# A change to a kernel

A Trainium2 kernel in raw Bass. Each change is traced through the code before it is run; then its result is given, and at the end why.

## The inputs

From the reference program:

~~~python
kernel_name = 'mk_sandwich_d2_jaxref_r8_db4dc8'
~~~

The reference program's inputs, by name, type and shape:

~~~text
L0_attn_x: float32 [8, 512, 128]
L0_attn_wq: float32 [1024, 128]
L0_attn_bq: float32 [1024]
L0_attn_wk: float32 [1024, 128]
L0_attn_bk: float32 [1024]
L0_attn_wv: float32 [1024, 128]
L0_attn_bv: float32 [1024]
L0_attn_wo: float32 [128, 1024]
L0_attn_bo: float32 [128]
L0_ffn_gate_w: float32 [64, 128]
L0_ffn_gate_bias: float32 [64]
L0_ffn_eg_w: float32 [64, 64, 128]
L0_ffn_eu_w: float32 [64, 64, 128]
L0_ffn_ed_w: float32 [64, 128, 64]
L0_ffn_sg_w: float32 [128, 128]
L0_ffn_su_w: float32 [128, 128]
L0_ffn_sd_w: float32 [128, 128]
L1_attn_W_in: float32 [512, 128]
L1_attn_conv_w: float32 [256, 1, 4]
L1_attn_conv_b: float32 [256]
L1_attn_W_xproj: float32 [33, 256]
L1_attn_W_dt: float32 [256, 1]
L1_attn_b_dt: float32 [256]
L1_attn_A_log: float32 [256, 16]
L1_attn_D: float32 [256]
L1_attn_W_out: float32 [128, 256]
L1_ffn_Ws1: float32 [128, 64]
L1_ffn_Ws2: float32 [64, 128]
L1_ffn_W1: float32 [8, 128, 64]
L1_ffn_W2: float32 [8, 64, 128]
L1_ffn_Wr: float32 [128, 8]
~~~

## The kernel

This version passes the check below. Parts that the changes do not touch are left out, as marked.

~~~python
from contextlib import ExitStack
import concourse.bass as bass
from concourse import mybir
F32 = mybir.dt.float32
F32R = mybir.dt.float32r
ALU = mybir.AluOpType
ACT = mybir.ActivationFunctionType
AX = mybir.AxisListType
P = 128
NB = 8
S = 512
NT = S // P
D = 128
H = 16
DK = 64
NP = H // 2
E, G, TG, TK = 64, 8, 4, 6
NHID = 8
WUCH = 8
NJ = 1 + E // 2
DI, DS, DC = 256, 16, 4
NI = DI // P
E2 = 8
NJ2 = 1 + E2 // 2
# ... lines 25 to 27 left out
TAKEN = -3e38
# ... lines 29 to 34 left out
SMALL, NSMALL = columns([
    ("cos", S), ("sin", S), ("bqk", NP * 4), ("bv", NP), ("bo", 1),
    ("gbias", E), ("convw", NI * DC), ("convb", NI), ("wx", NI * 64), ("wdt", NI), ("bdt", NI),
    ("alog", NI * DS), ("dskip", NI), ("wout", NI * D)])
ONCE, NONCE = columns([("eye", P), ("mask", P), ("sel", 1024), ("pick", 33), ("gate", E), ("wr", E2)])
PART_OFF = [0, 512, 1024, 896]
PROB_OFF = [0, 128, 384, 768]
def layers_kernel(nc, x_in, small_in, once_in, wqk_in, wv_in, wo_in, wg_in, wu_in, wd_in, win_in, w1_in, w2_in, out):
    ctx = ExitStack()
    with ctx:
        def sb(name, shape, dt=F32):
            return ctx.enter_context(nc.sbuf_tensor(name, shape, dt))
        small = sb("small", [P, NSMALL])
        def sm(name):
            a, b = SMALL[name]
            return small[:, a:b]
        wv_h, wv_l = sb("wv_h", [P, H * DK], F32R), sb("wv_l", [P, H * DK], F32R)
        wo_h, wo_l = sb("wo_h", [P, NP, D], F32R), sb("wo_l", [P, NP, D], F32R)
        wg_h = sb("wg_h", [P, NJ * P], F32R)
        wu_h = sb("wu_h", [P, NJ * P], F32R)
        win_h, win_l = sb("win_h", [P, 2 * DI], F32R), sb("win_l", [P, 2 * DI], F32R)
        w1_h, w1_l = sb("w1_h", [P, NJ2 * P], F32R), sb("w1_l", [P, NJ2 * P], F32R)
        w2 = sb("w2", [P, NJ2, D])
        gate_h, gate_l = sb("gate_h", [P, E], F32R), sb("gate_l", [P, E], F32R)
        wr_h, wr_l = sb("wr_h", [P, E2], F32R), sb("wr_l", [P, E2], F32R)
        ident_r, mask_r = sb("ident_r", [P, P], F32R), sb("mask_r", [P, P], F32R)
        pick_r = sb("pick_r", [P, 33], F32R)
        sel_r = sb("sel_r", [P, 1024], F32R)
        negA = sb("negA", [P, NI * DS])
        half_neg = sb("half_neg", [P, NT])
        ident = ident_r[:, :].bitcast(F32)
        x0, xA, xB = (sb(n, [P, NT, D]) for n in ("x0", "xA", "xB"))
        class Lane:
            def __init__(lane, n, bank):
                lane.name, lane.bank = n, bank
                lane.xn = sb("xn_" + n, [P, NT, D])
                lane.yT = lane.xn[:, :, :].rearrange("p a b -> p (a b)")
                lane.xT_h, lane.xT_l = sb("xT_h_" + n, [P, S], F32R), sb("xT_l_" + n, [P, S], F32R)
                lane.stats, lane.mv = sb("stats_" + n, [P, NT, 6]), sb("mv_" + n, [P, NT, 2])
                lane.ve, lane.rstd = sb("ve_" + n, [P, NT]), sb("rstd_" + n, [P, NT])
        bk = [ctx.enter_context(nc.psum_tensor(f"bank{i}", [P, S], F32)) for i in range(8)]
# ... lines 76 to 78 left out
                  ("B", F32): sb("work_b", [P, WORKB]), ("B", F32R): sb("workr_b", [P, WORKBR], F32R)}
        sizes = {("A", F32): WORK, ("A", F32R): WORKR, ("B", F32): WORKB, ("B", F32R): WORKBR}
        at = {k: 0 for k in spaces}
        def piece(*dims, dt=F32, lane="A"):
            n = 1
            for d in dims:
                n *= d
            k = (lane, dt)
            assert at[k] + n <= sizes[k], (k, at[k], n)
            a = spaces[k][:, at[k]:at[k] + n]
            at[k] += n
            if len(dims) == 2:
                a = a.rearrange("p (a b) -> p a b", b=dims[1])
            if len(dims) == 3:
                a = a.rearrange("p (a b c) -> p a b c", b=dims[1], c=dims[2])
            return a
        def again(lane, f32=0, f32r=0):
            at[(lane, F32)], at[(lane, F32R)] = f32, f32r
        v = piece(NT, H * DK)
        wqk = piece(2, 2, 4 * P, dt=F32R)
        ropeA, ropeB = piece(S), piece(S)
        q_rot, k_rot = piece(2, S), piece(2, S)
        prob = piece(2, 1280)
        probT = piece(2, 1280)
        o_h, o_l = piece(S, dt=F32R), piece(S, dt=F32R)
        nmax, rsum, rinv = piece(8), piece(8), piece(8)
        again("A", 0, 2 * 2 * 4 * P)
        wd = piece(NJ, D)
        wg_l = piece(NJ * P, dt=F32R)
        wu_l = spaces[("A", F32R)][:, 0:2 * WUCH * P].rearrange("p (a b) -> p a b", b=WUCH * P)
        sg = piece(2, S)
        su = piece(S)
        hid = piece(NHID, S)
        sc = piece(NT, E)
        gm, gr = piece(NT, G + 4), piece(NT, G + 4)
        g8 = piece(NT, 8)
        gmask = piece(NT, G)
        ms, sr = piece(NT, E + 2), piece(NT, E + 2)
        s8 = piece(NT, 8)
        csum = piece(NT)
        comb = piece(NT, E)
        cs = piece(NT, P)
        combT = piece(S, dt=F32R)
        xin = piece(NI, S + DC - 1, lane="B")
        ca, cb, u, sz, xs, delta, du, dBu, Cs = (piece(NI, S, lane="B") for _ in range(9))
        y1 = laneB.yT
        bc_r = piece(S, dt=F32R, lane="B")
        Bs = spaces[("B", F32)][:, 0:NI * S].rearrange("p (a b) -> p a b", b=S)
        dA, hc, hs = xs, ca, cb
        again("B")
        r2, rp2, h2 = (piece(2, S, lane="B") for _ in range(3))
        lg = piece(NT, E2, lane="B")
        v8 = piece(NT, 8, lane="B")
        e2, gate2 = piece(NT, lane="B"), piece(NT, lane="B")
# ... lines 133 to 141 stand in the diff
        wqk_split = nc.dram_tensor("wqk_split", (NP, P, 2, 4 * P), F32, kind="Internal").ap()
# ... lines 143 to 228 stand in the diff
        names = """x_in_ wv_in x_out out_done pow_ask pow_done xn_ready_a xn_turned_a xT_h_done_a xT_l_done_a y_copied_a y_turned_a
            xn_ready_b xn_turned_b xT_h_done_b xT_l_done_b y_copied_b y_turned_b
            dve_seq act_seq wqk0 wqk1 wg_low_in wu_low_in wd_in_ v_made v_kept proj_made rope_terms rope_sum
            s_made max_done exp_done rinv_done norm_done pt_made pt_kept pv_made o_h_done o_l_done wo_made
            x0_used lg_made lg_exp comb_turned comb_ask combT_done g_made u_made silu_done u_kept act1_done c_made hid_done down_made
            xz_made xin_done sz_done conv_done u_done xp_made bc_done dt_made xs_done sp_exp sp_w1 sp_ln delta_done
            spread_made spread_kept dA_done dBu_done scan_done hc_done y_made y1_done y2_done out_made
            l2_made l2_exp l2_ask p2_ask p2_turned pT2_done up2_made relu_done p2_made h2_done down2_made""".split()
        sem = {n: ctx.enter_context(nc.semaphore(n)) for n in names}
        first, last_sem = sem[names[0]], sem[names[-1]]
        NU = NI * DS
        SLOTS = 3 * H
        SPREAD, DECAY, SCAN, READ, SUM = 7, 8, 9, 10, 11
        LC, LD = 6, 7
        B0 = 6
        NEXT = 31
        B_POWER, B_POWER2 = 0, B0 + 23
        WCH = 11
        def turn(A, B, out_dst, x_src=None, x_next=None):
            def rope_bank(n):
                return bk[(2, 3, 4, 1)[n]] if n < 4 else bk[4]
            def value_bank(n):
                return bk[(0, 6, 2, 3)[n % 4]]
            def score_bank(n, qb):
                return bk[(3 * n + (0, 0, 1, 2)[qb]) % 2], P if qb == 1 else 0
            with nc.Block() as block:
                @block.sync
                def _(sp):
                    if A:
                        if x_src is not None:
                            sp.dma_start(x0[:, :, :], x_src.rearrange("o (t p) d -> (o p) t d", p=P)).then_inc(sem["x_in_"], 16)
                        for p in range(NP):
                            if p >= 2:
                                sp.wait_ge(sem["proj_made"], 4 * (p - 1))
                            sp.dma_start(wqk[:, p % 2, :, :].bitcast(F32), wqk_split[p]).then_inc(sem[f"wqk{p % 2}"], 16)
                        def load_wu(c):
                            w = slice(c * WUCH * P, min((c + 1) * WUCH, NJ) * P)
                            if c >= 2:
# ... lines 267 to 272 stand in the diff
                        for c in range(NJ // WCH):
                            w = slice(c * WCH * P, (c + 1) * WCH * P)
                            sp.dma_start(wg_l[:, w].bitcast(F32), wg_low[:, w]).then_inc(sem["wg_low_in"], 16)
                            sp.wait_ge(sem["wg_low_in"], 16 * (c + 1))
                            sp.dma_start(wd[:, c * WCH:(c + 1) * WCH, :].rearrange(flat), wd_in[:, w]).then_inc(sem["wd_in_"], 16)
                            sp.wait_ge(sem["wd_in_"], 16 * (c + 1))
                            if c == 0:
                                sp.wait_ge(sem["wu_low_in"], 16)
                                load_wu(1)
                                if x_next is not None:
                                    if x_src is not None:
                                        sp.wait_ge(sem["x_in_"], 16)
                                    sp.wait_ge(sem["x0_used"], 1)
                                    sp.dma_start(x0[:, :, :], x_next.rearrange("o (t p) d -> (o p) t d", p=P)).then_inc(sem["x_in_"], 16)
                        for c in range(2, -(-NJ // WUCH)):
                            sp.wait_ge(sem["wu_low_in"], 16 * c)
                            load_wu(c)
                    if B:
                        sp.wait_ge(sem["x_out"], 1)
                        sp.dma_start(out_dst.rearrange("o (t p) d -> (o p) t d", p=P), xB[:, :, :]).then_inc(sem["out_done"], 16)
                        sp.wait_ge(sem["out_done"], 16)
                @block.tensor
                def _(pe):
# ... lines 296 to 300 left out
                    def turn_xn(L, k):
                        if L is laneA and x_src is None:
# ... lines 303 to 317 left out
                    def xz(i):
# ... lines 319 to 322 left out
                        c = slice(i * P, (i + 1) * P)
                        mm3(bk[(7, 5)[i % NI]][:, :], win_h[:, c], win_l[:, c], laneB.xT_h[:, :], laneB.xT_l[:, :])\
                            .then_inc(sem["xz_made"], 1)
                    def xproj():
                        wx = sm("wx").rearrange("p (i n) -> p i n", n=64)
# ... lines 328 to 332 left out
                    def spread_row(row):
                        return mm(bk[5][:, :], pick_r[:, row:row + 1].broadcast_to([P, P]), bc_r[:, :], start=True, stop=True)
# ... lines 335 to 358 left out
                    def out_proj():
                        pe.wait_ge(sem["y2_done"], NI)
                        wout = sm("wout").rearrange("p (i n) -> p i n", n=D)
# ... lines 362 to 364 left out
                    def logits2():
                        wait_xT(laneB, 1)
                        for t in range(NT):
                            tt = slice(t * P, (t + 1) * P)
                            last = mm3(bk[5][:, t * E2:(t + 1) * E2], laneB.xT_h[:, tt], laneB.xT_l[:, tt], wr_h[:, :], wr_l[:, :])
# ... lines 370 to 375 left out
                    def up2(j):
                        c = slice(j * P, (j + 1) * P)
# ... lines 378 to 381 left out
                        mm3(bk[3][:, :], w1_h[:, c], w1_l[:, c], laneB.xT_h[:, :], laneB.xT_l[:, :]).then_inc(sem["up2_made"], 1)
                        if j:
# ... lines 384 to 386 left out
                            mm(bk[5][:, :], sel_r[0:E2, (j - 1) * P:j * P], pT2[0:E2, :], start=True, stop=True)\
                                .then_inc(sem["p2_made"], 1)
                    def down2(j):
                        pe.wait_ge(sem["h2_done"], j + 1)
                        k = P if j else 64
                        mm(bk[7][:, :], w2[0:k, j, :], h2[0:k, j % 2, :], start=(j == 0), stop=(j == NJ2 - 1))\
                            .then_inc(sem["down2_made"], 1)
                    def step_b(t):
# ... lines 395 to 406 left out
                        for j in range(1, NJ2):
# ... lines 408 to 413 left out
                    def values(n):
# ... lines 415 to 419 left out
                        tt, cc = slice(t * P, (t + 1) * P), slice(hf * 512, hf * 512 + 512)
                        mm3(value_bank(n)[:, :], laneA.xT_h[:, tt], laneA.xT_l[:, tt], wv_h[:, cc], wv_l[:, cc]).then_inc(sem["v_made"], 1)
                    def project(p, kind):
# ... lines 423 to 427 left out
                        c = slice(kind * P, kind * P + P)
                        mm3(rope_bank(n)[:, :], wqk[:, p % 2, 0, c], wqk[:, p % 2, 1, c], laneA.xT_h[:, :], laneA.xT_l[:, :])\
                            .then_inc(sem["proj_made"], 1)
                    def scores(n, qb):
                        p, r = n // 2, slice(DK * (n % 2), DK * (n % 2) + DK)
# ... lines 433 to 438 left out
                        rows, N = slice(qb * P, (qb + 1) * P), P * (qb + 1)
# ... lines 440 to 442 left out
                        mm(o[:, qb * P:N], ident_r[:, :], mask_r[:, :], start=False, stop=True).then_inc(sem["s_made"], 1)
# ... lines 444 to 456 left out
                    def weigh(p, terms):
# ... lines 458 to 462 left out
                        for kb in range(NT):
                            N = S - kb * P
                            for j in range(2):
                                n = 2 * p + j
                                last = mm(bk[4][DK * j:DK * j + DK, kb * P:S], v[:, kb, n * DK:n * DK + DK],
# ... lines 468 to 470 left out
                    def project_out(p):
                        pe.wait_ge(sem["o_h_done"], p + 1)
                        pe.wait_ge(sem["o_l_done"], p + 1)
                        last = mm3(bk[6][:, :], wo_h[:, p, :], wo_l[:, p, :], o_h, o_l, start=(p == 0), stop=(p == NP - 1))
# ... lines 475 to 482 left out
                    def head(n):
                        pp = (n + 3) // 2
                        more = n % 2 == 1 and pp < NP
                        if n + 1 < H:
# ... lines 487 to 494 left out
                        if n % 2 == 0 and n:
                            weigh(n // 2 - 1, 4 * min(NP, n // 2 + 2))
                        if n + 1 < H:
# ... lines 498 to 511 left out
                    def expert_logits():
                        wait_xT(laneA, 1)
                        for t in range(NT):
                            tt = slice(t * P, (t + 1) * P)
                            last = mm3(bk[4][:, t * E:(t + 1) * E], laneA.xT_h[:, tt], laneA.xT_l[:, tt], gate_h[:, :], gate_l[:, :])
                        last.then_inc(sem["lg_made"], 1)
                    def down(j):
# ... lines 519 to 524 left out
                        mm(bk[6][:, :], wd[:, j, :], hid[:, j % NHID, :], start=(j == 0), stop=(j == NJ - 1)).then_inc(sem["down_made"], 1)
                    def gate_up(j):
                        c = slice(j * P, (j + 1) * P)
# ... lines 528 to 531 left out
                        mm3(bk[j % 2][:, :], wg_h[:, c], wg_l[:, c], laneA.xT_h[:, :], laneA.xT_l[:, :]).then_inc(sem["g_made"], 1)
# ... lines 533 to 536 left out
                        lo = slice(j % WUCH * P, (j % WUCH + 1) * P)
                        mm3(bk[2][:, :], wu_h[:, c], wu_l[:, j // WUCH % 2, lo], laneA.xT_h[:, :], laneA.xT_l[:, :]).then_inc(sem["u_made"], 1)
                    def weights(j):
# ... lines 540 to 548 left out
                        rows = slice(32 * g, 32 * g + 32)
                        mm(bk[4][:, :], sel_r[rows, 64 * el:64 * el + P], combT[rows, :], start=True, stop=True,
                           tile_position=(32 * g, 0)).then_inc(sem["c_made"], 1)
                    def experts(t):
                        if t < NJ:
                            gate_up(t)
                        if 1 <= t - LC < NJ:
                            weights(t - LC)
                        if 0 <= t - LD < NJ:
# ... lines 558 to 577 left out
                    for n in range(H):
# ... lines 579 to 583 left out
                    if A:
                        weigh(NP - 1, 4 * NP)
                        project_out(NP - 1)
# ... lines 587 to 594 left out
                    for j in range(NJ + LD):
# ... lines 596 to 599 left out
                def _(act):
                    ac = nc.scalar.activation
                    def keep_xT(L, k):
                        act.wait_ge(sem["xn_turned_" + L.name], k + 1)
                        ac(L.xT_h[:, :], L.bank[:, :], ACT.Copy).then_inc(sem["xT_h_done_" + L.name], 1)
                    def keep_xin():
                        for i in range(NI):
                            act.wait_ge(sem["xz_made"], i + 1)
                            ac(xin[:, i, DC - 1:], bk[(7, 5)[i]][:, :], ACT.Copy).then_inc(sem["xin_done"], 1)
                    def silus():
# ... lines 610 to 612 left out
                        for i in range(NI):
                            act.wait_ge(sem["conv_done"], i + 1)
                            ac(u[:, i, :], cb[:, i, :], ACT.Silu, bias=sm("convb")[:, i:i + 1]).then_inc(sem["u_done"], 1)
                    def slot(k):
                        if not B:
                            return
                        if k == 3:
# ... lines 620 to 622 left out
                            ac(cb, ca, ACT.Exp, scale=-1.0).then_inc(sem["sp_exp"], 1)
# ... lines 624 to 627 left out
                        if 0 <= m < NU:
                            s = m // 2
                            act.wait_ge(sem["spread_made"], m + 1)
                            if m % 2 == 0:
# ... lines 632 to 635 left out
                                dst = Bs
                            else:
                                if s >= 2:
                                    act.wait_ge(sem["hc_done"], NI * (s - 1))
                                dst = Cs
                            ac(dst[:, s % 2, :], bk[5][:, :], ACT.Copy).then_inc(sem["spread_kept"], 1)
                        m = k - DECAY
                        if 0 <= m < NU:
# ... lines 644 to 648 left out
                            ac(dA[:, m % 2, :], delta[:, i, :], ACT.Exp, scale=negA[:, i * DS + s:i * DS + s + 1])\
                                .then_inc(sem["dA_done"], 1)
                    def step_b(t):
# ... lines 652 to 655 left out
                        if t == 5:
                            act.wait_ge(sem["l2_ask"], 1)
                            ac(gate2, e2, ACT.Exp).then_inc(sem["l2_exp"], 1)
                        for j in range(NJ2):
# ... lines 660 to 664 left out
                        if t == 21:
                            act.wait_ge(sem["down2_made"], NJ2)
                            ac(laneB.yT, bk[7][:, :], ACT.Copy).then_inc(sem["y_copied_b"], 1)
                    def keep_v(n):
                        act.wait_ge(sem["v_made"], n + 1)
                        ac(v[:, n // 2, n % 2 * 512:n % 2 * 512 + 512], value_bank(n)[:, :], ACT.Copy).then_inc(sem["v_kept"], 1)
                    def exps(n, qbs):
                        for qb in qbs:
                            un = 4 * n + qb
                            N = P * (qb + 1)
                            if qb == 0 and n >= 2:
                                act.wait_ge(sem["pt_made"], 3 * (n - 1))
                                act.wait_ge(sem["rinv_done"], n - 1)
                            act.wait_ge(sem["max_done"], un + (2 if qb == 0 else 1))
                            o, c0 = score_bank(n, qb)
                            ac(prob[:, n % 2, PROB_OFF[qb]:PROB_OFF[qb] + N], o[:, c0:c0 + N], ACT.Exp,
                               bias=nmax[:, un % 8:un % 8 + 1], accum_out=rsum[:, un % 8:un % 8 + 1]).then_inc(sem["exp_done"], 1)
                    def keep_turned(n, g):
                        if n >= 2 and g == 0:
                            act.wait_ge(sem["pv_made"], n // 2)
                        act.wait_ge(sem["pt_made"], 3 * n + g + 1)
                        N = 512 if g < 2 else 256
                        ac(probT[:, n % 2, 512 * g:512 * g + N], bk[2 + (3 * n + g) % 2][:, 0:N], ACT.Copy).then_inc(sem["pt_kept"], 1)
# ... lines 688 to 693 stand in the diff
                        if n + 1 < H:
                            exps(n + 1, (0, 1, 2))
                        slot(3 * n)
                        if n % 2 == 0 and n:
                            keep_o(n // 2 - 1)
                        if n + 1 < H:
                            exps(n + 1, (3,))
                        keep_turned(n, 0)
                        keep_turned(n, 1)
                        slot(3 * n + 1)
                        keep_turned(n, 2)
                        slot(3 * n + 2)
                    if A:
                        keep_xT(laneA, 0)
                        for n in range(4):
                            keep_v(n)
                    if B:
                        keep_xT(laneB, 0)
                    if A:
                        for n in range(4, 2 * NT):
# ... lines 714 to 719 left out
                    for n in range(H):
# ... lines 721 to 725 left out
                    if A:
                        keep_o(NP - 1)
                        act.wait_ge(sem["wo_made"], NP)
                        ac(laneA.yT, bk[6][:, :], ACT.Identity, bias=sm("bo")).then_inc(sem["y_copied_a"], 1)
                    if B:
                        act.wait_ge(sem["out_made"], 1)
                        ac(laneB.yT, bk[3][:, :], ACT.Copy).then_inc(sem["y_copied_b"], 1)
                    if A:
                        keep_xT(laneA, 1)
                        act.wait_ge(sem["lg_made"], 1)
                        ac(sc.rearrange(flat), bk[4][:, 0:NT * E], ACT.Exp, scale=-1.0).then_inc(sem["lg_exp"], 1)
                    for j in range(NJ + LD):
                        if A and j < NJ:
# ... lines 739 to 745 left out
                            ac(su, bk[2][:, :], ACT.Copy).then_inc(sem["u_kept"], 1)
                        step_b(j - B0)
                    if A:
                        act.wait_ge(sem["down_made"], NJ)
                        if B:
                            act.wait_ge(sem["x_out"], 1)
                        ac(laneB.yT, bk[6][:, :], ACT.Copy).then_inc(sem["y_copied_a"], 1)
                @block.vector
                def _(dve):
                    V = nc.vector
                    seq = [0]
                    def link(ins):
                        seq[0] += 1
                        ins.then_inc(sem["dve_seq"], 1)
                        dve.wait_ge(sem["dve_seq"], seq[0])
                    asked = [0]
                    def ask_norm(L, rows):
                        for t in range(NT):
                            ins = V.bn_stats(L.stats[:, t, :], rows(t))
                        link(ins)
                        for t in range(NT):
                            ins = V.bn_aggr(L.mv[:, t, :], L.stats[:, t, :])
                        link(ins)
# ... lines 769 to 773 left out
                    def norm_x(L, x, turn):
                        dve.wait_ge(sem["pow_done"], turn)
                        for t in range(NT):
                            ins = V.tensor_scalar(L.xn[:, t, :], x[:, t, :], L.mv[:, t, 0:1], L.rstd[:, t:t + 1], ALU.subtract, ALU.mult)
                        ins.then_inc(sem["xn_ready_" + L.name], 1)
                    def keep_xT(L, k):
                        dve.wait_ge(sem["xT_h_done_" + L.name], k + 1)
                        V.tensor_tensor(L.xT_l[:, :], L.bank[:, :], L.xT_h[:, :].bitcast(F32), ALU.subtract)\
# ... lines 782 to 785 left out
                    def add_y(L, dst, src, turn):
                        dve.wait_ge(sem["pow_done"], turn)
                        for t in range(NT):
                            ins = V.tensor_scalar(L.xn[:, t, :], L.bank[:, t * P:(t + 1) * P], L.mv[:, t, 0:1], L.rstd[:, t:t + 1],
                                                  ALU.subtract, ALU.mult)
                        link(ins)
                        return V.tensor_tensor(dst[:, :, :], src[:, :, :], L.xn[:, :, :], ALU.add)
                    cw = sm("convw").rearrange("p (i c) -> p i c", c=DC)
                    def conv(c):
                        if c == 0:
                            dve.wait_ge(sem["xin_done"], NI)
                        src, dst = (ca, cb) if c % 2 else (cb, ca)
                        for i in range(NI):
                            if c == 0:
                                ins = V.tensor_scalar(ca[:, i, :], xin[:, i, 0:S], cw[:, i, 0:1], None, ALU.mult)
                            else:
                                ins = V.scalar_tensor_tensor(dst[:, i, :], xin[:, i, c:c + S], cw[:, i, c:c + 1], src[:, i, :],
                                                             ALU.mult, ALU.add)
                            if c == DC - 1:
                                ins.then_inc(sem["conv_done"], 1)
                        if c < DC - 1:
                            link(ins)
                    def slot(k):
                        if not B:
                            return
                        if k == 1:
# ... lines 812 to 814 left out
                            V.tensor_tensor(bc_r[64:128, :], bk[7][0:64, :], bc_r[0:64, :].bitcast(F32), ALU.subtract).then_inc(sem["bc_done"], 1)
                        if k == 2:
                            dve.wait_ge(sem["dt_made"], 1)
                            for i in range(NI):
                                V.tensor_scalar(xs[:, i, :], bk[5][:, :], sm("wdt")[:, i:i + 1], sm("bdt")[:, i:i + 1], ALU.mult, ALU.add)\
                                 .then_inc(sem["xs_done"], 1)
                        if k == 4:
# ... lines 822 to 824 left out
                            link(V.scalar_tensor_tensor(cb, ca, 1.0, cb, ALU.subtract, ALU.subtract))
                        if k == 6:
                            dve.wait_ge(sem["sp_ln"], 1)
                            link(V.tensor_tensor(delta, delta, cb, ALU.subtract))
                            link(V.scalar_tensor_tensor(delta, xs, 0.0, delta, ALU.max, ALU.add))
                            V.tensor_tensor(du, delta, u, ALU.mult).then_inc(sem["delta_done"], 1)
                        m = k - SCAN
                        if 0 <= m < NU:
# ... lines 833 to 836 left out
                            V.tensor_tensor_scan(hs[:, m % 2, :], dA[:, m % 2, :], dBu[:, m % 2, :], 0.0, ALU.mult, ALU.add)\
                             .then_inc(sem["scan_done"], 1)
                        m = k - READ
                        if 0 <= m < NU:
# ... lines 841 to 845 left out
                            V.tensor_tensor(hc[:, i, :], hs[:, m % 2, :], Cs[:, s % 2, :], ALU.mult).then_inc(sem["hc_done"], 1)
# ... lines 847 to 855 left out
                    def gate_y():
                        dve.wait_ge(sem["y_made"], DS)
                        dve.wait_ge(sem["y1_done"], DS)
                        for i in range(NI):
                            ins = V.scalar_tensor_tensor(cb[:, i, :], u[:, i, :], sm("dskip")[:, i:i + 1], y1 if i else bk[7][:, :], ALU.mult, ALU.add)
                        link(ins)
                        dve.wait_ge(sem["sz_done"], NI)
                        for i in range(NI):
                            V.tensor_tensor(ca[:, i, :], cb[:, i, :], sz[:, i, :], ALU.mult).then_inc(sem["y2_done"], 1)
                    def hidden2(j):
# ... lines 866 to 869 left out
                        if j:
                            dve.wait_ge(sem["p2_made"], j)
                            link(V.tensor_tensor(rp2[:, j % 2, :], r, bk[5][:, :], ALU.mult))
                            V.tensor_tensor(h2[:, j % 2, :], rp2[:, j % 2, :], r, ALU.mult).then_inc(sem["h2_done"], 1)
                        else:
                            V.tensor_tensor(h2[:, 0, :], r, r, ALU.mult).then_inc(sem["h2_done"], 1)
                    b_turn = [0]
                    def step_b(t):
# ... lines 878 to 883 left out
                        if t == 4:
                            dve.wait_ge(sem["l2_made"], 1)
                            link(V.tensor_copy(lg.rearrange(flat), bk[5][:, 0:NT * E2]))
                            for i in range(NT):
                                ins = V.max(v8[:, i, :], lg[:, i, :])
                            link(ins)
                            V.tensor_tensor(e2, v8[:, :, 1], v8[:, :, 0], ALU.subtract).then_inc(sem["l2_ask"], 1)
                        if t == 5:
                            hidden2(0)
                        if t == 6:
# ... lines 894 to 898 left out
                            V.tensor_tensor(pr2, pr2, gate2.rearrange("p (a o) -> p a o", o=1).broadcast_to([P, NT, E2]), ALU.mult)\
# ... lines 900 to 903 left out
                        for j in range(1, NJ2):
# ... lines 905 to 910 left out
                    def rope_term(p, kind):
# ... lines 912 to 914 left out
                        tab = sm("sin" if kind % 2 else "cos")
                        bias = sm("bqk")[:, n:n + 1]
                        if m >= 1:
                            dve.wait_ge(sem["rope_sum"], m)
                        dst = ropeB if kind % 2 else ropeA
                        V.scalar_tensor_tensor(dst, rope_bank(n)[:, :], bias, tab, ALU.add, ALU.mult).then_inc(sem["rope_terms"], 1)
# ... lines 921 to 932 left out
                    def keep_o(p):
                        dve.wait_ge(sem["o_h_done"], p + 1)
                        V.scalar_tensor_tensor(o_l, bk[4][:, :], sm("bv")[:, p:p + 1], o_h.bitcast(F32), ALU.add, ALU.subtract)\
# ... lines 936 to 943 left out
                    def head(n):
                        pp = (n + 3) // 2
                        more = n % 2 == 1 and pp < NP
                        if n + 1 < H:
# ... lines 948 to 952 left out
                        if n + 1 < H:
# ... lines 954 to 961 left out
                        if n + 1 < H:
# ... lines 963 to 966 left out
                    def route():
                        s2 = sc.rearrange(flat)
# ... lines 969 to 973 left out
                        link(V.tensor_tensor(sc, sc, sm("gbias").rearrange("p (o e) -> p o e", o=1).broadcast_to([P, NT, E]), ALU.add))
                        link(V.tensor_reduce(gm[:, :, 0:G], sc.rearrange("p a (g e) -> p a g e", e=E // G), AX.X, ALU.max))
                        for t in range(NT):
                            ins = V.max(g8[:, t, :], gm[:, t, :])
                        link(ins)
                        for t in range(NT):
                            ins = V.match_replace(gr[:, t, :], g8[:, t, :], gm[:, t, :], TAKEN)
                        link(ins)
                        link(V.tensor_scalar(gmask, gr[:, :, 0:G], TAKEN, None, ALU.is_equal))
                        for t in range(NT):
                            ins = V.tensor_tensor(ms[:, t, 0:E].rearrange("p (g e) -> p g e", e=E // G),
                                                  sc[:, t, :].rearrange("p (g e) -> p g e", e=E // G),
                                                  gmask[:, t, :].rearrange("p (g o) -> p g o", o=1).broadcast_to([P, G, E // G]), ALU.mult)
                        link(ins)
                        for t in range(NT):
                            ins = V.max(s8[:, t, :], ms[:, t, :])
                        link(ins)
                        for t in range(NT):
                            ins = V.match_replace(sr[:, t, :], s8[:, t, :], ms[:, t, :], TAKEN)
                        link(ins)
                        link(V.scalar_tensor_tensor(comb, sr[:, :, 0:E], TAKEN, ms[:, :, 0:E], ALU.is_equal, ALU.mult))
# ... lines 995 to 997 left out
                        link(V.tensor_tensor(comb, comb, csum.rearrange("p (a o) -> p a o", o=1).broadcast_to([P, NT, E]), ALU.mult))
                        for t in range(NT):
                            c4 = cs[:, t, :].rearrange("p (g h e) -> p g h e", h=2, e=16)
                            ins = V.tensor_copy(c4[:, :, 0, :].bitcast(F32R), comb[:, t, :].rearrange("p (g e) -> p g e", e=16))
                        link(ins)
                        for t in range(NT):
                            c4 = cs[:, t, :].rearrange("p (g h e) -> p g h e", h=2, e=16)
                            ins = V.tensor_tensor(c4[:, :, 1, :], comb[:, t, :].rearrange("p (g e) -> p g e", e=16), c4[:, :, 0, :], ALU.subtract)
                        ins.then_inc(sem["comb_ask"], 1)
                    def weighted(j):
# ... lines 1008 to 1012 left out
                        V.tensor_tensor(hid[:, j % NHID, :], hid[:, j % NHID, :], bk[4][:, :], ALU.mult).then_inc(sem["hid_done"], 1)
# ... lines 1014 to 1016 left out
                    if x_src is not None:
# ... lines 1018 to 1038 left out
                    for n in range(H):
# ... lines 1040 to 1044 left out
                    if A:
                        keep_o(NP - 1)
                    if B:
                        gate_y()
                    if A:
                        ay = ask_y(laneA, 0)
                        ins = add_y(laneA, xA, x0, ay)
                        ins.then_inc(sem["x0_used"], 1)
# ... lines 1053 to 1066 left out
                    for j in range(NJ + LD):
                        if A and 1 <= j - LC < NJ:
                            weighted(j - LC)
                        step_b(j - B0)
                        if x_next is not None and j == NEXT:
                            dve.wait_ge(sem["x_in_"], 32 if x_src is not None else 16)
                            ax = ask_x(laneA, x0)
                        if x_next is not None and j == NEXT + 1:
                            norm_x(laneA, x0, ax)
                @block.gpsimd
                def _(pool):
# ... lines 1078 to 1083 left out
                    def slot(k):
                        m = k - DECAY
                        if B and 0 <= m < NU:
# ... lines 1087 to 1092 left out
                            Q.tensor_tensor(dBu[:, m % 2, :], du[:, i, :], Bs[:, s % 2, :], ALU.mult).then_inc(sem["dBu_done"], 1)
# ... lines 1094 to 1099 left out
                    def normalise(n):
                        pool.wait_ge(sem["rinv_done"], n + 1)
                        for qb in range(NT):
                            a = prob[:, n % 2, PROB_OFF[qb]:PROB_OFF[qb] + P * (qb + 1)]
                            c = 4 * (n % 2) + qb
                            Q.tensor_scalar(a, a, rinv[:, c:c + 1], 0.0, ALU.mult, ALU.add).then_inc(sem["norm_done"], 1)
# ... lines 1106 to 1111 left out
                    def head(n):
                        pp = (n + 3) // 2
                        slot(3 * n)
                        if n and n % 2 == 0 and n // 2 + 1 < NP:
                            rope_sum(2 * (n // 2 + 1) + 1)
                        slot(3 * n + 1)
                        if n % 2 == 1 and pp < NP:
                            rope_sum(2 * pp)
                        if n + 1 < H:
                            normalise(n + 1)
                        slot(3 * n + 2)
                    def gated(j):
# ... lines 1124 to 1127 left out
                        Q.tensor_tensor(hid[:, j % NHID, :], sg[:, j % 2, :], su, ALU.mult).then_inc(sem["act1_done"], 1)
                    if B:
                        power(laneB)
                    if x_src is not None:
# ... lines 1132 to 1136 left out
                    for n in range(H):
# ... lines 1138 to 1147 left out
                    for j in range(NJ + LD):
                        if B and j in (B_POWER, B_POWER2):
                            power(laneB)
                        if x_next is not None and j == NEXT:
                            power(laneA)
                        if A and j < NJ:
                            gated(j)
            nc.all_engine_barrier(sems_to_clear=range(first.num, last_sem.num + 1))
        turn(True, False, None, x_src=x_in[0:1], x_next=x_in[1:2])
# ... lines 1157 to 1160 left out
def kernel(**inputs):
# ... lines 1162 to 1166 left out
    half = DK // 2
    theta = (f32(10000.0) ** (np.arange(0, DK, 2, dtype=f32) / f32(DK))).astype(f32)
    freqs = (np.arange(S, dtype=f32)[:, None] * (f32(1.0) / theta)[None, :]).astype(f32)
    emb = np.concatenate([freqs, freqs], axis=-1).T
    sign = np.where(np.arange(DK) % 2 == 0, f32(-1), f32(1))[:, None]
    cos, sin = np.tile(np.cos(emb), (2, 1)), np.tile(np.sin(emb) * sign, (2, 1))
    r = np.arange(P)
    sel = (np.arange(1024)[None, :] // 64 == (r % 16)[:, None]).astype(f32)
    small = {
        "eye": np.eye(P, dtype=f32), "mask": np.where(r[None, :] > r[:, None], f32(MASKED), f32(0)),
        "cos": cos, "sin": sin, "sel": sel,
        "pick": ((r % 64)[:, None] == np.arange(33)[None, :]).astype(f32),
    }
    swap = np.arange(H * DK) ^ 1
    def by_pair(w):
        return w.T.reshape(D, NP, P)
    wq, wk, bq, bk_ = a["L0_attn_wq"], a["L0_attn_wk"], a["L0_attn_bq"], a["L0_attn_bk"]
    wqk = np.stack([by_pair(w) for w in (wq, wq[swap], wk, wk[swap])], axis=2).reshape(D, NP * 4 * P)
    small["bqk"] = np.stack([t.reshape(NP, P).T for t in (bq, bq[swap], bk_, bk_[swap])], axis=2)
    small["bv"] = a["L0_attn_bv"].reshape(NP, P).T
    small["bo"] = a["L0_attn_bo"].reshape(D, 1)
    small["gbias"] = np.broadcast_to(a["L0_ffn_gate_bias"], (P, E))
    small["convw"] = a["L1_attn_conv_w"].reshape(NI, P, DC).transpose(1, 0, 2)
    small["convb"] = a["L1_attn_conv_b"].reshape(NI, P).T
    wx = a["L1_attn_W_xproj"]
    wx = np.concatenate([wx[1:], wx[:1], np.zeros((31, DI), f32)], axis=0)
    small["wx"] = wx.T.reshape(NI, P, 64).transpose(1, 0, 2)
    small["wdt"] = a["L1_attn_W_dt"].reshape(NI, P).T
    small["bdt"] = a["L1_attn_b_dt"].reshape(NI, P).T
    small["alog"] = a["L1_attn_A_log"].reshape(NI, P, DS).transpose(1, 0, 2)
    small["dskip"] = a["L1_attn_D"].reshape(NI, P).T
    small["wout"] = a["L1_attn_W_out"].T.reshape(NI, P, D).transpose(1, 0, 2)
    small["gate"] = a["L0_ffn_gate_w"].T
    small["wr"] = a["L1_ffn_Wr"]
    packed, packed_once = (np.concatenate([np.ascontiguousarray(small[n]).reshape(P, -1) for n in names], axis=1)
# ... lines 1202 to 1205 left out
    w1 = np.concatenate([a["L1_ffn_Ws1"], np.zeros((D, 64), f32), a["L1_ffn_W1"].transpose(1, 0, 2).reshape(D, -1)], axis=1)
    w2 = np.concatenate([a["L1_ffn_Ws2"], np.zeros((64, D), f32), a["L1_ffn_W2"].reshape(-1, D)], axis=0)
    arrays = {
        "x": a["L0_attn_x"], "small": packed, "once": packed_once, "wqk": wqk, "wv": a["L0_attn_wv"].T,
        "wo": a["L0_attn_wo"].T.reshape(NP, P, D).transpose(1, 0, 2).reshape(P, NP * D),
        "wg": up(a["L0_ffn_sg_w"].T, a["L0_ffn_eg_w"]), "wu": up(a["L0_ffn_su_w"].T, a["L0_ffn_eu_w"]),
        "wd": wd.reshape(NJ, P, D).transpose(1, 0, 2).reshape(P, NJ * D),
        "win": a["L1_attn_W_in"].T, "w1": w1, "w2": w2.reshape(NJ2, P, D).transpose(1, 0, 2).reshape(P, NJ2 * D),
# ... lines 1214 to 1216 left out
    for name, t in arrays.items():
        t = np.ascontiguousarray(t)
        feeds[f"in_{name}"] = t
        args.append(nc.dram_tensor(f"in_{name}", t.shape, mybir.dt.from_np(t.dtype), kind="ExternalInput").ap())
    args.append(nc.dram_tensor("out_x", (NB, S, D), F32, kind="ExternalOutput").ap())
# ... lines 1222 to 1224 left out
~~~

## The check

Each version is built for the chip and then run in the instruction-level simulator with its race detector on. The run must end, and the outputs must be finite and agree with the reference within bounds. A version can fail by a data race, a semaphore race, a deadlock, NaN or inf, wrong values, a read of memory that it has not written, or a refusal by the build. The simulator fills memory that was never written with NaN and refuses most reads of bytes that still belong to an earlier tile. The race detector takes semaphore waits and drains, with what follows from them, as order. Queue order serves between TensorE's matmuls and transposes, except in the row-tile case below; on another engine it does not order a compute instruction's write after an earlier compute instruction's read, whatever the distance. It also counts as data races, when nothing orders them, two engines on one PSUM bank and 32-partition quadrant, reads included; two matmuls from different row tiles of one tiling mode into one bank and quadrant; and two Pool instructions in which different Q7 cores both read or both write the same 16 partitions, the cores being counted from each operand's start partition. A wait on an engine's compute instruction covers its earlier compute instructions. Most reads of SBUF or PSUM bytes last written under another tensor's name are refused, padding included.

## Change 1, to the kernel above

~~~diff
--- before.py
+++ after.py
@@ -133,9 +133,13 @@
         pr2 = piece(NT, E2, lane="B")
         pT2 = piece(S, dt=F32R, lane="B")
         again("A")
-        raw, raw2 = piece(NJ * P), piece(NJ * P)
+        again("B")
+        raw_wg, raw_wu = piece(NJ * P), piece(NJ * P)
         once = piece(NONCE)
-        raw_h, raw_l = piece(1024, dt=F32R), piece(1024, dt=F32R)
+        raw_wv, raw_qk, raw_wo = piece(H * DK, lane="B"), piece(NP * 4 * P, lane="B"), piece(H * DK, lane="B")
+        raw_win, raw_w1 = piece(2 * DI, lane="B"), piece(NJ2 * P, lane="B")
+        HALF = NJ * P // 2
+        passing = [piece(HALF, dt=F32R) for _ in range(3)]
         def on(name):
             a, b = ONCE[name]
             return once[:, a:b]
@@ -143,86 +147,88 @@
         wg_low, wu_low = (nc.dram_tensor(n, (P, NJ * P), F32, kind="Internal").ap() for n in ("wg_low", "wu_low"))
         flat = "p a b -> p (a b)"
         SCALE = DK ** -0.5
-        names0 = ["w_in", "store_low", "small_in_", "split_h", "split_l", "store_qk"]
-        s0 = {n: ctx.enter_context(nc.semaphore(n)) for n in names0}
         NQK = NP * 4 * P // 1024
+        def pass_on(r):
+            return passing[(r + 1) % 3]
+        jobs = [(raw_wv, "wv", wv_h[:, :], wv_l[:, :], None)]
+        jobs += [(raw_qk[:, 1024 * c:1024 * c + 1024], "qk", pass_on(c)[:, 0:1024], pass_on(c)[:, 1024:2048], c) for c in range(NQK)]
+        jobs += [(raw_wo, "wo", wo_h[:, :, :].rearrange(flat), wo_l[:, :, :].rearrange(flat), None),
+                 (raw_win, "win", win_h[:, :], win_l[:, :], None), (raw_w1, "w1", w1_h[:, :], w1_l[:, :], None)]
+        for n, (name, raw, high) in enumerate((("wg", raw_wg, wg_h), ("wu", raw_wu, wu_h))):
+            for c in range(2):
+                w, r = slice(c * HALF, c * HALF + HALF), NQK + 2 * n + c
+                jobs.append((raw[:, w], name, high[:, w], pass_on(r), r))
+        s0 = {n: ctx.enter_context(nc.semaphore(n)) for n in
+              ("small_in_", "once_in", "wv_in_", "qk_in_", "wo_in_", "win_in_", "w1_in_", "wg_in_", "wu_in_", "w2_in_",
+               "split_h", "split_l", "negA_done")}
+        stored = [ctx.enter_context(nc.semaphore(f"stored{r}")) for r in range(NQK + 4)]
+        def wait_stored(eng, r):
+            eng.wait_ge(stored[r], 64 if r < NQK else 16)
         with nc.Block() as block:
-            loads = [(raw[:, 0:1024], wv_in, wv_h[:, :], wv_l[:, :]),
-                     (raw[:, 1024:2048], wo_in, wo_h[:, :, :].rearrange("p a b -> p (a b)"), wo_l[:, :, :].rearrange("p a b -> p (a b)")),
-                     (raw[:, 2048:2560], win_in, win_h[:, :], win_l[:, :]),
-                     (raw[:, 2560:3200], w1_in, w1_h[:, :], w1_l[:, :]),
-                     (raw2[:, :], wg_in, wg_h[:, :], wg_l),
-                     (raw[:, :], wu_in, wu_h[:, :], wg_l)]
-            qk_loads = [(raw[:, 1024 * (c % 2):1024 * (c % 2) + 1024], wqk_in[:, 1024 * c:1024 * c + 1024]) for c in range(NQK)]
-            NL = len(loads)
             @block.sync
             def _(sp):
-                sp.dma_start(small[:, :], small_in).then_inc(s0["small_in_"], 16)
-                sp.dma_start(once, once_in).then_inc(s0["small_in_"], 16)
-                sp.wait_ge(s0["small_in_"], 32)
-                for dst, src, _, _ in loads:
-                    if src is wu_in:
-                        sp.wait_ge(s0["split_l"], 4)
-                    sp.dma_start(dst, src).then_inc(s0["w_in"], 16)
-                sp.wait_ge(s0["split_l"], NL - 1)
-                sp.dma_start(wg_low, wg_l.bitcast(F32)).then_inc(s0["store_low"], 16)
-                sp.wait_ge(s0["w_in"], 16 * NL)
-                sp.wait_ge(s0["split_l"], NL)
-                sp.dma_start(wu_low, wg_l.bitcast(F32)).then_inc(s0["store_low"], 16)
-                sp.dma_start(w2[:, :, :].rearrange("p a b -> p (a b)"), w2_in).then_inc(s0["small_in_"], 16)
-                for c, (dst, src) in enumerate(qk_loads):
-                    sp.wait_ge(s0["split_l"], NL + c - 1 if c else NL)
-                    sp.dma_start(dst, src).then_inc(s0["w_in"], 16)
-                    sp.wait_ge(s0["w_in"], 16 * (NL + c + 1))
-                    sp.wait_ge(s0["split_l"], NL + c + 1)
-                    for h in range(2):
-                        for part, t in ((0, raw_h), (1, raw_l)):
-                            sp.dma_start(wqk_split[2 * c + h, :, part, :], t[:, 512 * h:512 * h + 512].bitcast(F32)).then_inc(s0["store_qk"], 16)
-                    sp.wait_ge(s0["store_qk"], 64 * (c + 1))
-                sp.wait_ge(s0["small_in_"], 48)
-                sp.wait_ge(s0["store_low"], 32)
+                for dst, src, name in ((raw_wv, wv_in, "wv_in_"), (raw_qk, wqk_in, "qk_in_"), (small[:, :], small_in, "small_in_"),
+                                       (once, once_in, "once_in"), (raw_wo, wo_in, "wo_in_"),
+                                       (raw_win, win_in, "win_in_"), (raw_w1, w1_in, "w1_in_"), (raw_wg, wg_in, "wg_in_"),
+                                       (raw_wu, wu_in, "wu_in_"), (w2[:, :, :].rearrange(flat), w2_in, "w2_in_")):
+                    sp.dma_start(dst, src).then_inc(s0[name], 16)
+                for n, (_, name, high, low, r) in enumerate(jobs):
+                    if name == "qk":
+                        sp.wait_ge(s0["split_l"], n + 1)
+                        for h in range(2):
+                            for part, src in ((0, high), (1, low)):
+                                sp.dma_start(wqk_split[2 * r + h, :, part, :], src[:, 512 * h:512 * h + 512].bitcast(F32))\
+                                    .then_inc(stored[r], 16)
+                    elif r is not None:
+                        sp.wait_ge(s0["split_l"], n + 1)
+                        dst = wg_low if name == "wg" else wu_low
+                        c = (r - NQK) % 2
+                        sp.dma_start(dst[:, c * HALF:c * HALF + HALF], low.bitcast(F32)).then_inc(stored[r], 16)
+                for r in range(NQK + 2):
+                    wait_stored(sp, r)
+                sp.wait_ge(s0["w2_in_"], 16)
+            def wait_passed(eng, r):
+                if r is not None and r >= 3:
+                    wait_stored(eng, r - 3)
             @block.scalar
             def _(act):
-                for n, (t, _, hi, _) in enumerate(loads):
-                    act.wait_ge(s0["w_in"], 16 * (NL if n == NL - 1 else NL - 1))
-                    nc.scalar.activation(hi, t, ACT.Copy).then_inc(s0["split_h"], 1)
-                for c, (t, _) in enumerate(qk_loads):
-                    act.wait_ge(s0["w_in"], 16 * (NL + c + 1))
-                    if c:
-                        act.wait_ge(s0["store_qk"], 64 * c)
-                    th, tr = (w.rearrange("p (a k n) -> p a k n", k=2, n=2 * P) for w in (raw_h, t))
-                    nc.scalar.activation(th[:, :, 0, :], tr[:, :, 0, :], ACT.Copy, scale=SCALE)
-                    nc.scalar.activation(th[:, :, 1, :], tr[:, :, 1, :], ACT.Copy).then_inc(s0["split_h"], 1)
-                act.wait_ge(s0["small_in_"], 32)
-                nc.scalar.activation(negA[:, :], sm("alog"), ACT.Exp).then_inc(s0["split_h"], 1)
-                act.wait_ge(s0["split_h"], NL + NQK + 1)
+                for raw, name, high, _, r in jobs:
+                    act.wait_ge(s0[name + "_in_"], 16)
+                    if name == "qk":
+                        wait_passed(act, r)
+                        th, tr = (w.rearrange("p (a k n) -> p a k n", k=2, n=2 * P) for w in (high, raw))
+                        nc.scalar.activation(th[:, :, 0, :], tr[:, :, 0, :], ACT.Copy, scale=SCALE)
+                        nc.scalar.activation(th[:, :, 1, :], tr[:, :, 1, :], ACT.Copy).then_inc(s0["split_h"], 1)
+                    else:
+                        nc.scalar.activation(high, raw, ACT.Copy).then_inc(s0["split_h"], 1)
+                act.wait_ge(s0["small_in_"], 16)
+                nc.scalar.activation(negA[:, :], sm("alog"), ACT.Exp).then_inc(s0["negA_done"], 1)
+                act.wait_ge(s0["negA_done"], 1)
                 nc.scalar.mul(negA[:, :], negA[:, :], -1.0)
             @block.vector
             def _(dve):
-                for n, (t, _, hi, lo) in enumerate(loads):
+                for n, (raw, name, high, low, r) in enumerate(jobs):
                     dve.wait_ge(s0["split_h"], n + 1)
-                    if n == NL - 1:
-                        dve.wait_ge(s0["store_low"], 16)
-                    nc.vector.tensor_tensor(lo, t, hi.bitcast(F32), ALU.subtract).then_inc(s0["split_l"], 1)
-                for c, (t, _) in enumerate(qk_loads):
-                    dve.wait_ge(s0["split_h"], NL + c + 1)
-                    if c:
-                        dve.wait_ge(s0["store_qk"], 64 * c)
-                    tl, tr, th = (w.rearrange("p (a k n) -> p a k n", k=2, n=2 * P) for w in (raw_l, t, raw_h))
-                    for k, factor in ((0, SCALE), (1, 1.0)):
-                        ins = nc.vector.scalar_tensor_tensor(tl[:, :, k, :], tr[:, :, k, :], factor, th[:, :, k, :].bitcast(F32),
-                                                             ALU.mult, ALU.subtract)
+                    if name == "qk":
+                        tl, tr, th = (w.rearrange("p (a k n) -> p a k n", k=2, n=2 * P) for w in (low, raw, high))
+                        for k, factor in ((0, SCALE), (1, 1.0)):
+                            ins = nc.vector.scalar_tensor_tensor(tl[:, :, k, :], tr[:, :, k, :], factor, th[:, :, k, :].bitcast(F32),
+                                                                 ALU.mult, ALU.subtract)
+                    else:
+                        wait_passed(dve, r)
+                        ins = nc.vector.tensor_tensor(low, raw, high.bitcast(F32), ALU.subtract)
                     ins.then_inc(s0["split_l"], 1)
-                dve.wait_ge(s0["small_in_"], 32)
-                nc.vector.tensor_copy(gate_h[:, :], on("gate")).then_inc(s0["split_l"], 1)
-                nc.vector.tensor_copy(wr_h[:, :], on("wr")).then_inc(s0["split_l"], 1)
-                dve.wait_ge(s0["split_l"], NL + NQK + 2)
-                nc.vector.tensor_tensor(gate_l[:, :], on("gate"), gate_h[:, :].bitcast(F32), ALU.subtract)
-                nc.vector.tensor_tensor(wr_l[:, :], on("wr"), wr_h[:, :].bitcast(F32), ALU.subtract)
-                for t, name in ((ident_r, "eye"), (mask_r, "mask"), (pick_r, "pick"), (sel_r, "sel")):
-                    nc.vector.tensor_copy(t[:, :], on(name))
-                bq = sm("bqk").rearrange("p (a k) -> p a k", k=4)[:, :, 0:2]
-                nc.vector.tensor_scalar(bq, bq, SCALE, None, ALU.mult)
+                    if n == 0:
+                        dve.wait_ge(s0["once_in"], 16)
+                        for t, name in ((ident_r, "eye"), (mask_r, "mask"), (pick_r, "pick"), (sel_r, "sel"), (gate_h, "gate")):
+                            nc.vector.tensor_copy(t[:, :], on(name))
+                        nc.vector.tensor_copy(wr_h[:, :], on("wr")).then_inc(s0["once_in"], 1)
+                        dve.wait_ge(s0["once_in"], 17)
+                        nc.vector.tensor_tensor(gate_l[:, :], on("gate"), gate_h[:, :].bitcast(F32), ALU.subtract)
+                        nc.vector.tensor_tensor(wr_l[:, :], on("wr"), wr_h[:, :].bitcast(F32), ALU.subtract)
+                        dve.wait_ge(s0["small_in_"], 16)
+                        bq = sm("bqk").rearrange("p (a k) -> p a k", k=4)[:, :, 0:2]
+                        nc.vector.tensor_scalar(bq, bq, SCALE, None, ALU.mult)
             @block.gpsimd
             def _(pool):
                 nc.gpsimd.memset(half_neg[:, :], -0.5)
@@ -267,6 +273,9 @@
                                 sp.wait_ge(sem["u_made"], WUCH * (c - 1))
                             sp.dma_start(wu_l[:, c % 2, 0:w.stop - w.start].bitcast(F32), wu_low[:, w]).then_inc(sem["wu_low_in"], 16)
                         sp.wait_ge(sem["proj_made"], 4 * NP)
+                        if x_src is not None:
+                            wait_stored(sp, NQK + 2)
+                            wait_stored(sp, NQK + 3)
                         load_wu(0)
                         sp.wait_ge(sem["pv_made"], NP)
                         sp.wait_ge(sem["wo_made"], NP)
@@ -688,6 +697,8 @@
                     def keep_o(p):
                         if p:
                             act.wait_ge(sem["wo_made"], p)
+                        elif x_src is not None:
+                            wait_stored(act, NQK + 2)
                         act.wait_ge(sem["pv_made"], p + 1)
                         ac(o_h, bk[4][:, :], ACT.Identity, bias=sm("bv")[:, p:p + 1]).then_inc(sem["o_h_done"], 1)
                     def head(n):
~~~

### Trace

1. The diff, hunk by hunk.
 - Hunk 1: `again("B")`; `raw_wg, raw_wu` and `once` in lane A F32; five raw buffers in lane B F32; `passing`, three F32R pieces of `HALF`, in lane A.
 - Hunk 2: a `jobs` list; semaphores `s0` (13) and `stored` (8); SP issues ten loads, then the stores; ACT makes the high parts, DVE the low parts; of the stores, SP waits only for `range(NQK + 2)` inside the block.
 - Hunk 3: `load_wu(0)` is preceded by waits on `stored[6]` and `stored[7]` in the first turn.
 - Hunk 4: `keep_o(0)` on ACT waits for `stored[6]` in the first turn.

2. Space. NJ = 33, so NJ*P = 4224 and HALF = 2112. Lane A F32 holds 4224 + 4224 + once, as before. Lane A F32R now holds 3*2112 = 6336 elements, and the turn's own layout (2048 + `wg_l` 4224 + `combT` 512 = 6784) already needs more. Lane B F32 holds 1024 + 4096 + 1024 + 512 + 640 = 7296, while `xin` plus nine pieces of 1024 need 1030 + 9216 = 10246. All three fit, since those asserts passed.

3. Shapes and names. NQK = 8*512/1024 = 4. The jobs are 0 wv, 1-4 qk (r 0-3), 5 wo, 6 win, 7 w1, 8-9 wg (r 4, 5), 10-11 wu (r 6, 7). Every `name + "_in_"` exists in `s0`. `flat` and `NQK` are defined before use. The qk slices `[:, 0:1024]` and `[:, 1024:2048]` fit in 2112. `raw[:, w]`, `high[:, w]` and `low` are all 2112 wide. The views are rearranged and bitcast into legal SBUF operands for ACT and DVE.

4. Buffer rotation: `passing[(r + 1) % 3]` gives r0 p1, r1 p2, r2 p0, r3 p1, r4 p2, r5 p0, r6 p1, r7 p2. The column ranges are p0 0:2112, p1 2112:4224, p2 4224:6336. Is each reuse ordered?
 - r3: ACT runs `wait_passed(act, r)`, meaning `stored[0]` >= 64, before writing the high half. DVE has no such wait for qk, but `dve.wait_ge(s0["split_h"], n + 1)` follows that ACT instruction. The four stores carry 4*16 = 64.
 - r4: DVE waits `stored[1]` >= 64, the earlier user of p2. r5 waits `stored[2]` and r6 waits `stored[3]`.
 - r7 waits `stored[4]`, where r = 4 gives the value 16, matching its single store.
 DVE's own earlier reads and ACT's own earlier writes of a piece are also covered. SP issues each store after `split_l` n + 1, so completion of the store follows DVE's read, and that DVE read follows ACT's write.

5. Do the counts close? `split_h` rises once per job on ACT, the second qk activation carrying the increment. A wait on it covers the first activation. `split_l` rises once per job on DVE, to 12. SP waits n + 1 = 2, 3, 4, 5 for qk and 9 to 12 for wg and wu. Each is met by one engine's stream only.

6. Deadlock? SP issues all ten loads with no wait. At n = 1 it needs `split_l` 2, which needs DVE jobs 0 and 1; DVE's extra work after job 0 waits only on `once_in` and `small_in_`, both already issued. ACT at job 4 needs `stored[0]`, which SP issued after `split_l` 2. DVE at job 8 needs `stored[1]`, issued after `split_l` 3. DVE at job 11 needs `stored[4]`, issued after `split_l` 9. Every dependency points backward, so there is no cycle.

7. Could `once_in` be a semaphore race, carrying both a DMA's 16 and a DVE 1? The DVE increment is on an instruction behind `dve.wait_ge(s0["once_in"], 16)`, so only the load can meet 16, and 17 needs the `wr_h` copy as well. That wait covers the earlier `gate_h` copy too. The Trainium skill advises a dedicated semaphore for DMA that is 0 at first use; it is 0 when this DMA runs, and no later DMA uses it. A residue of builder risk stays with the mix.

8. Other reads in the block. ACT's Exp reads `sm("alog")` behind `small_in_` >= 16, and the multiply follows `negA_done`. The `bq` scaling follows DVE's own `small_in_` wait and touches other columns than `alog`. `w2` is covered by SP's wait. Each raw buffer is loaded under its own semaphore, waited by ACT, then inherited by DVE through `split_h`. The old code left its last DVE copies to the block's end; in both versions engine instructions are ordered there.

9. The real novelty: stores r6 and r7 may still be reading p1 and p2 (2112:6336) during the first turn. Who touches those columns?
 - `wqk` is 0:2048, in p0, last used by r5, which SP waits inside the block. `wqk_split` reads come after `stored[0..3]`.
 - `o_h` is 2048:2560 and overlaps p1. `keep_o(0)` waits `stored[NQK + 2]`, which is r6, before the write. p0's tail is covered by r5.
 - `o_l` is 2560:3072, written by DVE after `o_h_done`, so it inherits that wait.
 - `wu_l` is 0:2048, and its source `wu_low` is read only after SP's waits on both r6 and r7 with value 16.
 - `wg_l` is 2048:6272 and is loaded by SP after the same waits.

10. `combT` is 6272:6784. Does its write overlap r7's read of 4224:6336? Yes, over columns 6272:6336. Only SP waits `stored[7]`. The order can pass through `load_wu(0)`, `wu_low_in`, PE's `gate_up`, and then the transpose of the combine weights. `weights` first runs at t = 7, after `gate_up(0)`. The lines holding the transpose and PE's `wu_low_in` wait are left out, so this link cannot be read off. If the transpose came before `gate_up(0)`, nothing printed would order it against `stored[7]`.

11. Later turns: the waits are conditional on `x_src`, and `stored` lies outside the range cleared by the end-of-turn barrier. SP has consumed both stores in turn 1. Lane B's raw data is dead before a B turn begins. V's region 0:4096 holds `raw_wg`, read only by ACT and DVE inside the first block.

12. Weighing. Space, rotation, counts and deadlock close. The riskiest access is `o_h` over the still-moving p1, closed by `wait_stored(act, NQK + 2)`; the 64 shared columns of `combT` rest on an unseen but plausible chain. The forecast is a pass, with a data race there as the main alternative.

Verdict before the run: it passes the check (chance of passing: 82 in 100).

### Result

The version passed the check.

## Why change 1 passed

A near version failed with a semaphore race:

~~~text
SemaphoreRace: Activation (I-108) waits for semaphore $113 parts_out >= 64, which can be met by SP (I-63) (incremented it to 16), SP (I-64) (incremented it to 32), SP (I-65) (incremented it to 48), SP (I-66) (incremented it to 64) and also by SP (I-73) (incremented it to 144), SP (I-74) (incremented it to 160), SP (I-75) (incremented it to 176), SP (I-76) (incremented it to 192): on hardware the wait may pass after either.
~~~

From that version to this one (the hunks that bear on the fault; 2 others are left out):

~~~diff
--- before.py
+++ after.py
@@ -161,6 +161,8 @@
         s0 = {n: ctx.enter_context(nc.semaphore(n)) for n in
               ("small_in_", "once_in", "wv_in_", "qk_in_", "wo_in_", "win_in_", "w1_in_", "wg_in_", "wu_in_", "w2_in_",
-               "split_h", "split_l", "negA_done", "parts_out", "low_out_g", "low_out_u")}
-        PARTS = NP * 2 * 16
+               "split_h", "split_l", "negA_done")}
+        stored = [ctx.enter_context(nc.semaphore(f"stored{r}")) for r in range(NQK + 4)]
+        def wait_stored(eng, r):
+            eng.wait_ge(stored[r], 64 if r < NQK else 16)
         with nc.Block() as block:
             @block.sync
@@ -177,19 +179,16 @@
                             for part, src in ((0, high), (1, low)):
                                 sp.dma_start(wqk_split[2 * r + h, :, part, :], src[:, 512 * h:512 * h + 512].bitcast(F32))\
-                                    .then_inc(s0["parts_out"], 16)
+                                    .then_inc(stored[r], 16)
                     elif r is not None:
                         sp.wait_ge(s0["split_l"], n + 1)
-                        dst, out_sem = (wg_low, "low_out_g") if name == "wg" else (wu_low, "low_out_u")
+                        dst = wg_low if name == "wg" else wu_low
                         c = (r - NQK) % 2
-                        sp.dma_start(dst[:, c * HALF:c * HALF + HALF], low.bitcast(F32)).then_inc(s0[out_sem], 16)
-                sp.wait_ge(s0["parts_out"], PARTS)
-                sp.wait_ge(s0["low_out_g"], 32)
+                        sp.dma_start(dst[:, c * HALF:c * HALF + HALF], low.bitcast(F32)).then_inc(stored[r], 16)
+                for r in range(NQK + 2):
+                    wait_stored(sp, r)
                 sp.wait_ge(s0["w2_in_"], 16)
             def wait_passed(eng, r):
                 if r is not None and r >= 3:
-                    if r - 3 < NQK:
-                        eng.wait_ge(s0["parts_out"], 64 * (r - 2))
-                    else:
-                        eng.wait_ge(s0["low_out_g"], 16 * (r - 2 - NQK))
+                    wait_stored(eng, r - 3)
             @block.scalar
             def _(act):
~~~

The place most likely to break is the reuse of the three `passing` pieces while stores still read them. `r` = 3 takes the piece of `r` = 0, and ACT overwrites it after `wait_passed(act, r)`, that is `eng.wait_ge(stored[r], 64 if r < NQK else 16)` on `stored[0]`.

In the near version that wait was `parts_out` >= 64. All four qk jobs incremented the one semaphore, and SP issued their stores without waiting for the earlier ones to finish. The message shows it: SP I-63 to I-66 can meet 64, and so can I-73 to I-76, a later group of four. So Activation I-108 could pass while a store of the first job was still reading its piece. The Trainium skill's DMA page states the same rule: with two DMAs in flight on one semaphore, the later one's early engine completions fill the count, so each in-flight slot needs its own.

Here each `stored[r]` receives only its own job's increments: four stores of 16 for qk, one of 16 for wg or wu. Each wait asks for that full total, so no other job can meet it. `low_out_g` and `low_out_u` were shared in the same way by two stores each. The message does not name it.

On a chip. No chip run of this version is shown, and a pass in the simulator leaves that open.

The trace in hindsight. Step 4 decided it: the rotation, with each reuse waiting for the full count of one job's semaphore. Step 4 checked 64 and 16 but did not spell out that a semaphore shared between jobs fails where a later job's increments are ordered neither after the wait nor after the increments that it counts.

Step 5's "Each is met by one engine's stream only" speaks of `split_h` and `split_l`, and is true of them; it does not cover the semaphores that the stores increment.

Step 7's doubt over `once_in` carrying 16 and then 1 is settled for the checker by the pass. Step 10 rested on left-out lines for `combT` against the `stored[7]` store; the pass settles that order for the checker. Step 2's totals rested on asserts of the earlier layout; the build confirms them.

To carry over. When several DMA stores are allowed in flight at once and buffers are reused behind them, check that each reuse waits for the full count of that buffer's stores, and that every increment of the same semaphore that the wait does not count is ordered after the wait or after the increments that it counts.
